# A change to a kernel

A Trainium2 kernel in raw Bass. Each change is traced through the code before it is run; then its result is given, and at the end why.

## The inputs

From the reference program:

~~~python
kernel_name = 'mk_decoder_preln_d2_seqx_r8_99a5a8'
~~~

The reference program's inputs, by name, type and shape:

~~~text
x: float32 [4, 256, 256]
ctx_2048: float32 [4, 256, 256]
itok_BxS_13_99985: int32 [4, 256]
L0_attn_Wqkv: float32 [256, 768]
L0_attn_Wo: float32 [256, 256]
L0_ffn_Wg: float32 [16, 256]
L0_ffn_W1: float32 [16, 176, 256]
L0_ffn_W3: float32 [16, 176, 256]
L0_ffn_W2: float32 [16, 256, 176]
L0_ffn_Ws1: float32 [352, 256]
L0_ffn_Ws3: float32 [352, 256]
L0_ffn_Ws2: float32 [256, 352]
L1_attn_w_qkv: float32 [768, 256]
L1_attn_w_proj: float32 [256, 256]
L1_ffn_w_gate: float32 [1024, 256]
L1_ffn_w_up: float32 [1024, 256]
L1_ffn_w_down: float32 [256, 1024]
L1_ffn_ln_weight: float32 [1024]
~~~

## The kernel

This version passes the check below. Parts that the changes do not touch are left out, as marked.

~~~python
from contextlib import ExitStack
import numpy as np
import concourse.bass as bass
from concourse import mybir
ALU = mybir.AluOpType
ACT = mybir.ActivationFunctionType
AX = mybir.AxisListType
F32 = mybir.dt.float32
F16 = mybir.dt.float16
BF16 = mybir.dt.bfloat16
I32 = mybir.dt.int32
U32 = mybir.dt.uint32
RADD = bass.bass_isa.ReduceOp.add
RMAX = bass.bass_isa.ReduceOp.max
P = 128
B, S, D = 4, 256, 256
T = B * S
KT = D // P
JT = S // P
# ... lines 20 to 22 left out
INTER, E0 = 176, 16
SHARED = 2 * INTER
MOE_ROWS = E0 * INTER + SHARED
MOE_TILES = -(-MOE_ROWS // P)
MOE_PAD = MOE_TILES * P
MOE_PAIRS = -(-MOE_TILES // 2)
E1, F1 = 4, 256
# ... lines 30 to 41 left out
ALL_MOE = B * MOE_PAIRS
MIXED = {it: (MOE_PAIRS * (it - 2), MOE_PAIRS) for it in range(2, 2 + B)}
MIXED[6] = (ALL_MOE, 2 * HASH_PAIRS)
MIXED[7] = (ALL_MOE + 2 * HASH_PAIRS, HASH_PAIRS)
MIXED[8] = (ALL_MOE + 3 * HASH_PAIRS, HASH_PAIRS)
def pair_of(n):
    return ("moe", n // MOE_PAIRS, n % MOE_PAIRS) if n < ALL_MOE else \
           ("hash", (n - ALL_MOE) // HASH_PAIRS, (n - ALL_MOE) % HASH_PAIRS)
# ... lines 50 to 57 left out
def tiles_of(n):
    return 1 if n < ALL_MOE and 2 * (n % MOE_PAIRS) + 1 == MOE_TILES else 2
# ... lines 60 to 67 left out
W_SLICES = 3 * B
# ... lines 69 to 91 left out
def gate_bank(n):
    return 4 + n % 2 if n < ALL_MOE else (4, 5, 1)[(n - ALL_MOE) % 3]
def up_bank(n):
    return 5 - n % 2 if n < ALL_MOE else gate_bank(n)
C_ID, C_QK, C_KQ, C_COS, C_SIN, C_SELH, C_PAD = 0, P, 2 * P, 3 * P, 3 * P + 32, 3 * P + 64, 3 * P + 80
C_COLS = C_PAD + 12
def constants():
    c = np.zeros((P, C_COLS), np.float32)
    r = np.arange(P)
    c[:, C_ID:C_ID + P] = np.eye(P)
    c[:, C_QK:C_QK + P] = np.where(r[None, :] > r[:, None], MASKED, 0.0)
    c[:, C_KQ:C_KQ + P] = np.where(r[:, None] > r[None, :], MASKED, 0.0)
    inv = (1.0 / np.float32(10000.0) ** (2.0 * np.arange(HD // 2, dtype=np.float32) / HD)).astype(np.float32)
    th = np.outer(np.arange(S, dtype=np.float32), inv).astype(np.float32)
    cos, sin = np.cos(th).astype(np.float32), np.sin(th).astype(np.float32)
    c[:, C_COS:C_COS + 32] = np.repeat(cos, 2, axis=1).reshape(JT, P, HD).transpose(1, 0, 2).reshape(P, 32)
    s2 = np.stack([-sin, sin], axis=-1).reshape(S, HD)
    c[:, C_SIN:C_SIN + 32] = s2.reshape(JT, P, HD).transpose(1, 0, 2).reshape(P, 32)
    for row in (0, 16, 64, 80):
# ... lines 111 to 129 stand in the diff
        def sb(name, shape, dt, at=None):
            size = int(np.prod(shape[1:])) * {F32: 4, F16: 2, BF16: 2, I32: 4}[dt]
            if at is None:
                at = cursor[0]
                cursor[0] += -(-size // 32) * 32
            t = nc.alloc_sbuf_tensor_at(name, shape, dt, offset=at)
            assert at + size <= nc.sbuf_usable_end, (name, at + size)
            return t
        def sig(name, per=1):
            return Signal(ctx.enter_context(nc.semaphore(name)), per)
        xs = sb("xs", [P, 2 * B, D], F32)
        cst = sb("cst", [P, C_COLS], F32)
        id16 = sb("id16", [P, P], F16)
# ... lines 143 to 150 left out
        c8 = sb("c8", [P, B, KT, D], F16)
        wt = sb("wt", [P, 3, TERN], F16, at=wt_at)
        assert cursor[0] >= wt_at + 3 * TERN * 2
        wt0 = sb("wt0", [P, TERN], F16)
        csw = sb("csw", [P, B, KT, 2], F32)
        ch = sb("ch", [P, B, KT, D], F16)
        cl = sb("cl", [P, B, KT, D], F16)
        wh = [sb(f"w{n}h", [P, W_COLS], F16) for n in (1, 3)]
        wl = [sb(f"w{n}l", [P, W_COLS], F16) for n in (1, 3)]
        w2h = sb("w2h", [P, W_COLS], F16)
        w2l = sb("w2l", [P, W_COLS], F16)
        stage_at = cursor[0]
        stage = sb("stage", [P, STAGES, W_SLICE], F32)
        w0s = sb("w0s", [P, 2080], F32, at=stage_at)
        hs = sb("hs", [P, 3, 512], F32, at=stage_at)
        hh = sb("hh", [P, 2, 512], F16, at=stage_at + 6144)
# ... lines 167 to 173 stand in the diff
        pk0 = sb("pk0", [P, 2, 2, 512], F32)
        pk1e = sb("pk1e", [P, 2, 512], F32)
        qst = sb("qst", [P, JT, H, 64], F16)
        kst = sb("kst", [P, JT, H, 64], F16)
# ... lines 178 to 186 left out
        yTh = sb("yTh", [P, KT, S], F16)
        yTl = sb("yTl", [P, KT, S], F16)
        ra_at = cursor[0]
# ... lines 190 to 209 left out
        qh = sb("qh", [P, JT, D], F16)
        qq = sb("qq", [P, JT, D], F16)
        lgt = sb("lgt", [P, JT, E0], F32)
        lnm = sb("lnm", [P, JT], F32)
        lex = sb("lex", [P, JT, E0], F32)
        lsm = sb("lsm", [P, JT], F32)
        lrc = sb("lrc", [P, JT], F32)
        prob = sb("prob", [P, JT, E0], F32)
# ... lines 218 to 220 left out
        gs = sb("gs", [P, JT, 4], F32)
        gs1 = sb("gs1", [P, JT, 4], F32)
        mk = sb("mk", [P, JT, 20], F32)
# ... lines 224 to 235 stand in the diff
        wms = sb("wms", [P, 5], F32)
        winv = sb("winv", [P, 5], F32)
        cam = sb("cam", [P, 16], F32)
# ... lines 239 to 242 left out
        w_at = stage_at - 6 * 2 * W_COLS
# ... lines 244 to 264 left out
        cd = sb("cd", [P, E1, KT, D], F32, at=w_at + 55616)
        ps = ctx.enter_context(nc.psum_tensor("ps", [P, 8, 512], F32))
        def bank16(n, dt=F16):
            return ps[:, n, :].bitcast(dt)
        ident = cst[:, C_ID:C_ID + P]
        def slice_of(q):
# ... lines 271 to 273 left out
            return (w1, w3, w2)[n][:, cols], high[:, cols], low[:, cols]
# ... lines 275 to 277 left out
        d_id = sig("d_id")
        d_wqkv = sig("d_wqkv")
        d_w0 = sig("d_w0")
# ... lines 281 to 286 stand in the diff
        d_out = sig("d_out", 16)
        k_pool = sig("k_pool")
        k_const = sig("k_const")
# ... lines 290 to 342 left out
        ctk_ok = sig("ctk_ok")
        lg_ex = sig("lg_ex")
        cw_T = sig("cw_T")
        cw_ok = sig("cw_ok")
        wst_hi = sig("wst_hi")
        wst_lo = sig("wst_lo")
        abs_ok = sig("abs_ok")
        p_step = sig("p_step")
        t_scale = sig("t_scale")
# ... lines 352 to 358 stand in the diff
        e_hi = sig("e_hi")
        e_lo = sig("e_lo")
        e_add = sig("e_add")
# ... lines 362 to 371 left out
        f_ev = sig("f_ev", 2)
        f_dn = sig("f_dn")
        f_add = sig("f_add")
# ... lines 375 to 380 stand in the diff
        xb = xs[:, :, :].rearrange("p (b j) d -> p b j d", b=B)
        order = [("head", 0), ("head", 1)]
        for it in range(ITS):
# ... lines 384 to 393 left out
        for it in range(ITS):
# ... lines 395 to 398 left out
        for it in range(ITS):
# ... lines 400 to 402 left out
        for it in range(ITS - 1):
# ... lines 404 to 407 left out
        def _(sp):
            sp.dma_start(xb[:, 0:1], x_v[:, 0:1]).then_inc(d_x.sem, 16)
            sp.dma_start(cst[:, :], const).then_inc(d_c.sem, 16)
            sp.dma_start(w0s[:, 0:KT * QKV], w0[:, 0:KT * QKV]).then_inc(d_wqkv.sem, 16)
            sp.dma_start(id16[:, :], ident16).then_inc(d_id.sem, 16)
            sp.dma_start(xb[:, 1:B], x_v[:, 1:B]).then_inc(d_rest.sem, 16)
            sp.dma_start(w0s[:, KT * QKV:2048], w0[:, KT * QKV:2048]).then_inc(d_w0.sem, 16)
# ... lines 415 to 431 stand in the diff
            with sp.Fori(0, B) as b:
                sp.wait_ge(f_add.sem, 2 * b + 2)
                sp.dma_start(out_v[:, bass.ds(b, 1)], xb[:, bass.ds(b, 1)]).then_inc(d_out.sem, 16)
            sp.wait_ge(d_out.sem, 16 * B)
        @block.gpsimd
        def _(g):
            def rsqrt_ln(kind, b):
# ... lines 439 to 448 left out
                if by_scalar(kind, b):
                    g.wait_ge(rstd_ok.sem, ln + 1)
                    g.tensor_tensor(nmr[:, ln % 2, :], nsh[:, ln % 2, :], rstd[:, ln % 2, :], ALU.mult).then_inc(shift_ok.sem, 1)
            def split_lo(q):
# ... lines 453 to 456 left out
                for a in range(0, W_SLICE, LOW_PIECE):
                    cols = slice(a, a + LOW_PIECE)
                    last = g.tensor_tensor(low[:, cols], stage[:, q % STAGES, cols], high[:, cols], ALU.subtract)
                last.then_inc(wst_lo.sem, 1)
            def limited(it, n):
                for par in range(2):
                    g.wait_ge(p_ok.sem, p_ok.at(it, 2 * n + par + 1))
                    part = pk1[n // 3][:, par, :].rearrange("p (h q) -> p h q", q=P) if n % 3 == 0 else \
# ... lines 465 to 470 stand in the diff
                ins.then_inc(p_step.sem, 1)
                g.wait_ge(p_step.sem, step[0])
            def ternary(n):
                g.wait_ge(abs_ok.sem, 2 * n + 3)
                stepped(g.partition_all_reduce(aall[:, 0:4], asum[:, 0:4], P, RADD))
                stepped(g.tensor_tensor(wsc[:, 0:1], aall[:, 0:1], aall[:, 1:2], ALU.add))
                if n == 0:
                    g.tensor_scalar(wms[:, 0:1], wsc[:, 0:1], 1.0 / (QKV * D), 1e-5, ALU.mult, ALU.max)
                    stepped(g.tensor_scalar(wms[:, 1:2], aall[:, 2:3], 1.0 / (D * D), 1e-5, ALU.mult, ALU.max))
                else:
                    stepped(g.tensor_scalar(wms[:, n + 1:n + 2], wsc[:, 0:1], 1.0 / (INNER * D), 1e-5, ALU.mult, ALU.max))
                ks = slice(0, 2) if n == 0 else slice(n + 1, n + 2)
                g.tensor_tensor(winv[:, ks], wms[:, ks], half[:, 2:2 + ks.stop - ks.start], ALU.pow).then_inc(t_scale.sem, 1)
                g.wait_ge(t_scale.sem, n + 1)
                parts = [(0, QKV * KT, 0), (QKV * KT, TERN, 1)] if n == 0 else [(0, TERN, n + 1)]
                w = tstage[:, :]
                for a, z, k in parts:
                    last = g.tensor_scalar(w[:, a:z], w[:, a:z], winv[:, k:k + 1], ROUND, ALU.mult, ALU.add)
                stepped(last)
                stepped(g.tensor_scalar(w, w, ROUND + 1.0, ROUND - 1.0, ALU.min, ALU.max))
                if n == 1:
                    g.wait_ge(lg_ok.sem, B)
                    g.wait_ge(xa_ok.sem, B)
                g.tensor_scalar(wt0[:, :] if n == 0 else wt[:, n - 1, :], w, -ROUND, 1.0, ALU.add, ALU.mult).then_inc(tern_q.sem, 1)
            def products(t, c):
# ... lines 496 to 501 left out
                g.tensor_tensor(fw[:, j, c * 512:(c + 1) * 512], fh[:, j, c * 512:(c + 1) * 512],
                                lnwb[:, c * 512:(c + 1) * 512], ALU.mult).then_inc(f_w.sem, 1)
# ... lines 504 to 512 left out
            def low_parts(it, j):
# ... lines 514 to 516 left out
                g.tensor_tensor(qst[:, j, :, 2 * HD:3 * HD], q, qst[:, j, :, 0:HD], ALU.subtract)
                g.tensor_tensor(kst[:, j, :, HD:2 * HD], k, kst[:, j, :, 0:HD], ALU.subtract).then_inc(qk_st.sem, 1)
            def cleared():
# ... lines 520 to 523 left out
                for vt in vts:
                    g.memset(vt[:, :, :, :], 0.0)
                g.memset(qst[:, :, :, 48:64], 0.0)
# ... lines 527 to 533 stand in the diff
            def context_maximum():
                g.wait_ge(c_amax.sem, 1)
                g.partition_all_reduce(cam2[:, :], cam[:, :], P, RMAX).then_inc(c_all.sem, 1)
            def context_split():
                g.wait_ge(c_hi.sem, 1)
                for b in range(B):
                    last = g.tensor_tensor(cl[:, b, :, :], cs[:, b, :, :], ch[:, b, :, :], ALU.subtract)
# ... lines 541 to 552 left out
            for q in range(7, W_SLICES):
                split_lo(q)
            low_parts(2, 0)
            low_parts(2, 1)
            rsqrt_ln("context", 1)
# ... lines 558 to 606 stand in the diff
            limited(6, 2)
            limited(6, 3)
            limited(6, 4)
            limited(6, 5)
            ternary(3)
# ... lines 612 to 644 left out
        def _(pe):
            def turn32(src, ready, value, bank=7):
                pe.wait_ge(ready, value)
                for kt in range(KT):
                    for j in range(JT):
                        mm = pe.transpose(ps[:, bank, kt * S + j * P:kt * S + (j + 1) * P],
                                          src[:, j, kt * P:(kt + 1) * P], ident)
                mm.then_inc(fT.sem, 1)
            def awake(bank, count):
                for _ in range(count):
                    pe.matmul(ps[:, bank, :], idb[:, :], selh[:, 0:4, :], start=True, stop=True, skip_group_check=True)
# ... lines 656 to 662 stand in the diff
                    for j in range(JT):
                        mm = pe.transpose(bank16(bank)[:, kt * S + j * P:kt * S + (j + 1) * P],
                                          src[:, j, kt * P:(kt + 1) * P], id16[:, :])
# ... lines 666 to 672 left out
            def unit(n):
                first = 8 * (n // 3)
                return ([first + 2 * i for i in range(4)], P) if n % 3 == 0 else \
                       ([first + 4 * (n % 3 - 1) + 2 * i for i in range(2)], S)
# ... lines 677 to 693 left out
            def scores_max(it, n):
# ... lines 695 to 697 left out
                if it == 0 and n == 0:
                    pe.wait_ge(k_const.sem, 1)
                    pe.wait_ge(k_pool.sem, 3)
# ... lines 701 to 716 left out
                first = max_bank(it, n)
                for par in range(2):
                    bank = ps[:, first + par, :].rearrange("p (h k) -> p h k", k=width)
# ... lines 720 to 734 left out
            def maxima_turned(it):
                pe.wait_ge(m_lo.sem, m_lo.at(it, 1))
                if 2 <= it <= B + 1:
                    pe.wait_ge(cw_ok.sem, it - 1)
# ... lines 739 to 742 left out
            def scores_exp(it, n):
# ... lines 744 to 753 left out
                first = exp_bank(it, n)
                for par in range(2):
                    if is_limited(it):
                        break
                    bank = ps[:, first + par, :].rearrange("p (h q) -> p h q", q=width)
# ... lines 759 to 822 left out
            def project(it, j):
                if it == ITS:
                    return
                if j == 0:
# ... lines 827 to 829 left out
                    if it == B:
                        pe.wait_ge(tern_q.sem, 1)
# ... lines 832 to 836 left out
                for bank, a, z in ((6, 0, 512), (7, 512, QKV)):
                    if it < B:
                        mm = three(ps[:, bank, 0:z - a], lh, ll, lambda kt: W(w0h, kt, a, z), lambda kt: W(w0l, kt, a, z))
                    else:
                        for kt in range(KT):
                            mm = pe.matmul(ps[:, bank, 0:z - a], lh(kt), wt0[:, kt * QKV + a:kt * QKV + z],
                                           start=(kt == 0), stop=(kt == 1))
                mm.then_inc(qkv_ok.sem, 1)
            def router_turned(it):
                pe.wait_ge(ctk_ok.sem, it)
# ... lines 847 to 853 stand in the diff
            def logits(b):
                pe.wait_ge(f_lo.sem, f_turn["router", b] + 1)
                s = slot_of("moe", b)
                for j in range(JT):
                    rows = slice(j * P, (j + 1) * P)
                    mm = three(ps[:, back_bank(b + 1), j * E0:(j + 1) * E0],
                               lambda kt: yah[:, s, kt, rows], lambda kt: yal[:, s, kt, rows],
                               lambda kt: WG(w0h, kt), lambda kt: WG(w0l, kt))
                mm.then_inc(lg_ok.sem, 1)
            def gate(n):
                kind, b, p = pair_of(n)
# ... lines 865 to 876 stand in the diff
                    pe.wait_ge(e_add.sem, turn - 2)
                    if turn == 2 * HASH_PAIRS + 2:
# ... lines 879 to 881 left out
                first_product(n, 0, gate_bank(n), e_a)
            def up(n):
# ... lines 884 to 890 stand in the diff
                s = slot_of(kind, b)
                for par in range(tiles_of(n)):
                    for m, (a, c) in enumerate(((0, 0), (0, 1), (1, 0))):
                        for kt in range(KT):
                            w = (wh, wl)[a][which][:, kt * MOE_PAD + (2 * p + par) * P:kt * MOE_PAD + (2 * p + par + 1) * P] \
                                if kind == "moe" else (ch, cl)[a][:, p, kt, par * P:(par + 1) * P]
# ... lines 897 to 912 stand in the diff
                if kind == "moe":
                    pe.wait_ge(e_lo.sem, n + 1)
                    if p == 0 and b:
                        pe.wait_ge(xm_ok.sem, b)
                    bank, first, final = 1, p == 0, n + 1 == pairs_upto(kind, b)
                    terms = [(hh[:, n % 2], w2h), (hh[:, n % 2], w2l), (hl[:, n % 2], w2h)]
                else:
                    pe.wait_ge(e_hb.sem, n + 1)
                    if n == ALL_MOE:
                        pe.wait_ge(d_cd.sem, 16)
                    bank, first, final = gate_bank(n), True, True
                    terms = [(hs[:, n % 3], None)]
                for par in range(last + 1):
                    for j in range(JT):
                        for m, (inner, w) in enumerate(terms):
                            w = cd[:, p, par, :] if w is None else w[:, (2 * p + par) * D:(2 * p + par + 1) * D]
                            mm = pe.matmul(ps[:, bank, j * D:(j + 1) * D],
                                           inner[:, par * S + j * P:par * S + (j + 1) * P], w,
                                           start=(first and par == 0 and j == 0 and m == 0),
                                           stop=(final and par == last and m + 1 == len(terms)),
                                           skip_group_check=True)
                mm.then_inc(e_dn.sem, 1)
            def gates(it, k):
                if k < MIXED.get(it, (0, 0))[1]:
                    gate(MIXED[it][0] + k)
            def ups(it, k):
                if k < MIXED.get(it, (0, 0))[1]:
# ... lines 940 to 947 stand in the diff
                if is_mixture(it):
                    down(MIXED[it][0] + MOE_PAIRS - 1)
            def gate_up(t, c):
# ... lines 951 to 954 left out
                if u == 0:
                    pe.wait_ge(tern_q.sem, 4)
# ... lines 957 to 970 left out
            def rounded_turned(b):
                bank = rounded_bank(b)
# ... lines 973 to 1265 left out
        def _(act):
            first_cols = KT * QKV
            def first_weights_high(part):
                cols = (slice(0, first_cols), slice(first_cols, 2080))[part]
                act.wait_ge((d_wqkv, d_w0)[part].sem, (16, 32)[part])
                act.activation(w0h[:, cols], w0s[:, cols], ACT.Copy).then_inc(w0_hi.sem, 1)
            def masks_made():
# ... lines 1273 to 1276 left out
                act.activation(selh[:, :, :], cst[:, C_SELH:C_SELH + H, None].to_broadcast([P, H, P]),
                               ACT.Copy).then_inc(k_const.sem, 1)
            def context_high():
                act.wait_ge(d_ctx.sem, 16)
                act.activation(ch[:, :, :, :], cs[:, :, :, :], ACT.Copy).then_inc(c_hi.sem, 1)
# ... lines 1282 to 1295 left out
            def split_hi(kind, b, dst, bank=7):
                act.wait_ge(fT.sem, f_turn[kind, b] + 1)
                act.activation(dst, ps[:, bank, :].rearrange("p (k t) -> p k t", k=KT), ACT.Copy).then_inc(f_hi.sem, 1)
            def output_high(it):
                split_hi("output", it, yTh[:, :, :])
            def rounded_rows(kind, b):
# ... lines 1302 to 1311 left out
                act.activation(dst[:, :, :], qf[:, :, :], ACT.Copy, bias=-ROUND).then_inc(ready.sem, 1)
            def quantised(kind, b, bank=7):
                act.wait_ge(q_T.sem, q_turn[kind, b] + 1)
                act.activation(yTh[:, :, :], bank16(bank)[:, 0:KT * S].rearrange("p (k t) -> p k t", k=KT),
                               ACT.Copy).then_inc(q_ev.sem, 1)
# ... lines 1317 to 1323 left out
            def stacks(it, j):
                if it == ITS:
                    return
                if it == 0 and j == 0:
                    act.wait_ge(k_pool.sem, 3)
# ... lines 1329 to 1337 left out
            def turned_queries(it, u):
# ... lines 1339 to 1341 left out
                act.activation(qTs[it % 2][:, 4 * u:4 * u + 4, :], bank16(6)[:, :].rearrange("p (a t) -> p a t", a=4),
                               ACT.Copy).then_inc(st_a.sem, 1)
            def turned_keys(it, u):
# ... lines 1345 to 1347 left out
                act.activation(kTs[it % 2][:, 4 * u:4 * u + 4, :], bank16(7)[:, :].rearrange("p (a t) -> p a t", a=4),
                               ACT.Copy).then_inc(st_d.sem, 1)
            def turned(it, h):
                act.wait_ge(av_ok.sem, av_ok.at(it, 2 * h + 2))
                act.activation(oTs[:, :, :], ps[:, 0, :].rearrange("p (g t) -> p g t", g=2), ACT.Copy).then_inc(oT_ok.sem, 1)
# ... lines 1353 to 1357 left out
            def maxima_turned(it):
                act.wait_ge(m_T.sem, m_T.at(it, 1))
                act.activation(mT[:, :], bank16(0, BF16)[:, 0:S], ACT.Copy).then_inc(m_ok.sem, 1)
            def exponentials(it, n):
# ... lines 1362 to 1364 left out
                for par in range(2):
                    dst = pk1[n // 3][:, par, :] if n % 3 == 0 else pk0[:, n % 3 - 1, par, :]
                    act.activation(dst, ps[:, exp_bank(it, n) + par, :], ACT.Exp,
# ... lines 1368 to 1372 left out
                    quantised("head", it)
            def router_exp(b):
                act.wait_ge(lg_d.sem, b + 1)
# ... lines 1376 to 1382 stand in the diff
                    act.wait_ge(c_done.sem, 1)
                    act.wait_ge(c_lo.sem, 1)
                act.activation(slice_of(q)[1], stage[:, q % STAGES, :], ACT.Copy).then_inc(wst_hi.sem, 1)
# ... lines 1386 to 1393 left out
            def silu_of(n):
                act.wait_ge(e_a.sem, n + 1)
                if n >= 3:
                    act.wait_ge(e_lo.sem if n - 3 < ALL_MOE else e_dn.sem, n - 2)
# ... lines 1398 to 1404 stand in the diff
                act.activation(hh[:, n % 2, 0:w], hs[:, n % 3, 0:w], ACT.Copy).then_inc(e_hi.sem, 1)
            def sil(it, k):
                first, count = MIXED.get(it, (0, 0))
                if k and is_mixture(it):
                    inner_high(first + k - 1)
                if k < count:
                    silu_of(first + k)
            def high_left(it):
                if is_mixture(it):
                    inner_high(MIXED[it][0] + MOE_PAIRS - 1)
            def rounded_turned(b):
                act.wait_ge(fr_T.sem, b + 1)
                act.activation(fyT[:, b % 2, :, :], bank16(rounded_bank(b))[:, 0:KT * S].rearrange("p (k t) -> p k t", k=KT),
                               ACT.Copy).then_inc(fr_ev.sem, 1)
# ... lines 1419 to 1437 left out
            def down(t):
                for c in range(2):
                    act.wait_ge(f_qT.sem, f_qT.at(t, c + 1))
                    act.activation(fqT[:, t % 2, 4 * c:4 * c + 4, :],
                                   ps[:, FFN_TURN + c, :].rearrange("p (c t) -> p c t", c=4),
                                   ACT.Copy, bias=-ROUND).then_inc(f_ev.sem, 1)
# ... lines 1444 to 1625 left out
        def _(dve):
            start, count = [0], [0]
            def link(ins):
                count[0] += 1
                ins.then_inc(v_step.sem, 1)
                dve.wait_ge(v_step.sem, start[0] + count[0])
            TT, TS = dve.tensor_tensor, dve.tensor_scalar
# ... lines 1633 to 1655 left out
            def normalised(kind, b, dst=y, own=True):
# ... lines 1657 to 1664 left out
                for j in range(JT):
                    last = TS(dst[:, j, :], tile_of(b % B, j), mv[:, ln % 2, j, 0:1], rstd[:, ln % 2, j:j + 1],
                              ALU.subtract, ALU.mult)
# ... lines 1668 to 1671 left out
                return xs[:, 2 * b + j, :]
            def constants_made():
                dve.wait_ge(d_c.sem, 16)
# ... lines 1675 to 1681 stand in the diff
                for e in range(1, E1):
                    last = TS(tge[:, :, e], tkf[:, :], float(e * (VOCAB // E1)), None, ALU.is_ge)
                link(last)
                TT(toh[:, :, :], tge[:, :, 0:E1], tge[:, :, 1:E1 + 1], ALU.subtract).then_inc(t_ok.sem, 1)
            def first_weights_low(part):
                a, z = ((0, KT * QKV), (KT * QKV, 2080))[part]
                dve.wait_ge(w0_hi.sem, part + 1)
                TT(w0l[:, a:z], w0s[:, a:z], w0h[:, a:z], ALU.subtract).then_inc(w0_lo.sem, 1)
# ... lines 1690 to 1709 left out
            def split_lo(kind, b, dst, high, bank=7):
                dve.wait_ge(f_hi.sem, f_turn[kind, b] + 1)
                TT(dst, ps[:, bank, :].rearrange("p (k t) -> p k t", k=KT), high, ALU.subtract).then_inc(f_lo.sem, 1)
# ... lines 1713 to 1715 left out
            def int8(kind, b, src, scales):
# ... lines 1717 to 1725 left out
                TS(sc[:, 0:2], ri[:, 0:2], 127.0, None, ALU.mult).then_inc(r_sc.sem, 1)
            def low_parts(it, j):
# ... lines 1728 to 1733 left out
                TT(kst[:, j, :, HD:2 * HD], k, kst[:, j, :, 0:HD], ALU.subtract).then_inc(qk_st.sem, 1)
            def maximum(it, n):
# ... lines 1736 to 1738 left out
                first = 8 * (n // 3) + (4 * (n % 3 - 1) if n % 3 else 0)
# ... lines 1740 to 1774 left out
            def queries_keys(it, j):
# ... lines 1776 to 1778 left out
                if it < B:
# ... lines 1780 to 1788 left out
                    TT(rr[:, j, :], rA[:, :], rB[:, :], ALU.add).then_inc(rope_ok.sem, 1)
                else:
                    TS(rr[:, j, :], ps[:, 6, :], scalh[:, it % 2, j:j + 1], None, ALU.mult).then_inc(rope_ok.sem, 1)
                dve.wait_ge(rope_ok.sem, rope_ok.at(it, j + 1))
            def router_scores(b):
# ... lines 1794 to 1796 left out
                TT(lgt[:, :, :], lg, lnm[:, :, None].to_broadcast([P, JT, E0]), ALU.add).then_inc(lg_d.sem, 1)
            def router_groups(b):
# ... lines 1799 to 1810 left out
                link(TT(gs[:, :, :], gm[:, :, 0:4], gr[:, :, 0:4], ALU.is_gt))
                link(TS(gs1[:, :, :], gs[:, :, :], -1.0, None, ALU.add))
            def router_experts(b):
                for j in range(JT):
                    last = TT(cw[:, j, :].rearrange("p (g e) -> p g e", g=4), prob[:, j, :].rearrange("p (g e) -> p g e", g=4),
                              gs[:, j, :, None].to_broadcast([P, 4, 4]), ALU.mult)
                link(last)
                for j in range(JT):
                    last = TT(mk[:, j, 0:E0].rearrange("p (g e) -> p g e", g=4), cw[:, j, :].rearrange("p (g e) -> p g e", g=4),
                              gs1[:, j, :, None].to_broadcast([P, 4, 4]), ALU.add)
                link(last)
                for j in range(JT):
                    last = dve.max(tt[:, j, :], mk[:, j, 0:E0])
                link(last)
                link(dve.tensor_copy(tt[:, :, 4:8], mk[:, :, 16:20]))
# ... lines 1826 to 1845 stand in the diff
                TT(hl[:, n % 2, 0:w], hs[:, n % 3, 0:w], hh[:, n % 2, 0:w], ALU.subtract).then_inc(e_lo.sem, 1)
            def own_added(n):
                kind, b, p = pair_of(n)
                turn = n - ALL_MOE
# ... lines 1850 to 1854 left out
                for j in range(JT):
                    last = dve.scalar_tensor_tensor(tile_of(b, j), ps[:, gate_bank(n), j * D:(j + 1) * D],
                                                    toh[:, 2 * b + j, p:p + 1], tile_of(b, j), ALU.mult, ALU.add)
                last.then_inc(e_add.sem, 1)
                dve.wait_ge(e_add.sem, turn + 1)
            def hb(it, k):
                first, count = MIXED.get(it, (0, 0))
                if k and is_mixture(it) and not (k == 8 and it < B):
                    inner_low(first + k - 1)
# ... lines 1864 to 1871 stand in the diff
                    own_added(first + k - 1)
            def experts_added(b):
                dve.wait_ge(e_dn.sem, pairs_upto("moe", b))
                TT(xj(b), xj(b), ps[:, 1, :].rearrange("p (j d) -> p j d", j=JT), ALU.add).then_inc(xm_ok.sem, 1)
                dve.wait_ge(xm_ok.sem, b + 1)
            def mixture_ended(it):
                if is_mixture(it):
                    inner_low(MIXED[it][0] + MOE_PAIRS - 1)
# ... lines 1880 to 1889 left out
            def inner(t, c):
# ... lines 1891 to 1895 left out
                dve.scalar_tensor_tensor(fh[:, j, cols], ps[:, ffn_banks(t, c)[1], :], gg[:, b % 2, 1, j:j + 1],
                                         fs[:, j, cols], ALU.mult, ALU.mult).then_inc(f_h.sem, 1)
# ... lines 1898 to 1901 left out
            def rounded(t):
# ... lines 1903 to 1910 left out
                TS(gd[:, one], gc[:, one], 127.0, rms[:, one], ALU.mult, ALU.mult).then_inc(f_g.sem, 1)
            def added(t):
                b, j = divmod(t, 2)
                dve.wait_ge(f_dn.sem, t + 1)
                dve.scalar_tensor_tensor(tile_of(b, j), ps[:, ffn_out_bank(t), 0:D], gf[:, j:j + 1], tile_of(b, j),
                                         ALU.mult, ALU.add).then_inc(f_add.sem, 1)
# ... lines 1917 to 2049 left out
            def output_added(b):
                dve.wait_ge(att_ok.sem, b + 1)
                TT(xj(b), xj(b), ps[:, 6, :].rearrange("p (j d) -> p j d", j=JT), ALU.add).then_inc(x_ok.sem, 1)
# ... lines 2053 to 2069 left out
            def context_added(b):
# ... lines 2071 to 2075 left out
                TT(xj(b), xj(b), rr[:, :, D:2 * D], ALU.add).then_inc(x_ok.sem, 1)
# ... lines 2077 to 2080 left out
            def ternary_added(it):
                b = it - B
                dve.wait_ge(att_ok.sem, it + 1)
                for j in range(JT):
                    last = dve.scalar_tensor_tensor(tile_of(b, j), ps[:, out_bank(it), j * D:(j + 1) * D], scal[:, j:j + 1],
                                                    tile_of(b, j), ALU.mult, ALU.add)
                last.then_inc(xt_ok.sem, 1)
                dve.wait_ge(xt_ok.sem, b + 1)
            moments_of("head", 0)
            constants_made()
# ... lines 2091 to 2097 stand in the diff
                low_parts(0, j)
            maximum(0, 0)
            moments_of("head", 1)
            for n in range(1, 6):
                maximum(0, n)
            maxima_low(0)
            first_norm(1)
# ... lines 2105 to 2110 stand in the diff
            last = ITS - 1
            rounded_norm(0)
            hb(last, 0)
# ... lines 2114 to 2118 left out
            inner(0, 0)
# ... lines 2120 to 2122 left out
            inner(0, 1)
# ... lines 2124 to 2179 left out
def kernel(x, ctx_2048, itok_BxS_13_99985, L0_attn_Wqkv, L0_attn_Wo, L0_ffn_Wg, L0_ffn_W1, L0_ffn_W3, L0_ffn_W2,
# ... lines 2181 to 2184 left out
    def rows(w):
        w = np.asarray(w)
        return np.ascontiguousarray(w.reshape(-1, P, w.shape[1]).transpose(1, 0, 2).reshape(P, -1))
    def padded(w):
# ... lines 2189 to 2194 stand in the diff
    arrays = {
        "x": np.asarray(x),
        "tok": np.ascontiguousarray(np.asarray(itok_BxS_13_99985).reshape(2 * B, P).T),
# ... lines 2198 to 2209 stand in the diff
            for n, a in arrays.items()}
    out = nc.dram_tensor("out_x", (B, S, D), F32, kind="ExternalOutput").ap()
    decoder(nc, out=out, **args)
    r = _run(nc, [{f"in_{n}": a for n, a in arrays.items()}], core_ids=[0])
    return r.results[0]["out_x"]
~~~

## The check

Each version is built for the chip and then run in the instruction-level simulator with its race detector on. The run must end, and the outputs must be finite and agree with the reference within bounds. A version can fail by a data race, a semaphore race, a deadlock, NaN or inf, wrong values, a read of memory that it has not written, or a refusal by the build. The simulator fills memory that was never written with NaN and refuses most reads of bytes that still belong to an earlier tile.

## Change 1, to the kernel above

~~~diff
--- before.py
+++ after.py
@@ -111,19 +111,21 @@
         c[row:row + 16, C_SELH:C_SELH + 16] = np.eye(16)
     c[:, C_PAD:C_PAD + 12] = -np.arange(2, 14, dtype=np.float32)
     return c
-def selection():
-    sel0 = np.zeros((P, MOE_PAD), np.float16)
-    for e in range(E0):
-        sel0[e, e * INTER:(e + 1) * INTER] = 1
-        sel0[16 + e, e * INTER:(e + 1) * INTER] = 1
-    sel0[32, E0 * INTER:MOE_ROWS] = 1
-    return sel0
+SHARE_PAIRS = E0 // 2
+MASKED_PAIRS = SHARE_PAIRS + (INTER - P) // 8 // 2
+def inner_order():
+    rows = [e * INTER + r for e in range(E0) for r in range(P)]
+    for t in range((INTER - P) // 8):
+        rows += [e * INTER + P + 8 * t + r for r in range(8) for e in range(E0)]
+    return rows + list(range(E0 * INTER, MOE_PAD))
+def share_turn(n):
+    return MASKED_PAIRS * (n // MOE_PAIRS) + min(n % MOE_PAIRS, MASKED_PAIRS)
 class Signal:
     def __init__(self, sem, per):
         self.sem, self.per = sem, per
     def at(self, turn, k):
         return turn * self.per + k
-def decoder(nc, x, tok, w0, wg, ctxT, w1, w3, w2, tern, lnw, const, ident16, sel0, out):
+def decoder(nc, x, tok, w0, wg, ctxT, w1, w3, w2, tern, lnw, const, ident16, out):
     ctx = ExitStack()
     with ctx:
         cursor = [-(-nc.sbuf_base // 32) * 32]
@@ -167,7 +169,12 @@
         hl = sb("hl", [P, 2, 512], F16)
         tstage = sb("tstage", [P, TERN], F32, at=stage_at + 8192)
         absj = sb("absj", [P, 1024], BF16, at=stage_at + 16384)
-        sels = sb("sels", [P, MOE_PAD], F16)
+        shs_at = cursor[0]
+        shs = sb("shs", [P, 3, 2 * S], F32)
+        ones = sb("ones", [P, JT, P], F16, at=shs_at)
+        tge = sb("tge", [P, 2 * B, E1 + 1], F32, at=stage_at + 18432)
+        tkf = sb("tkf", [P, 2 * B], F32, at=stage_at + 18432 + 160)
+        toh = sb("toh", [P, 2 * B, E1], F32, at=stage_at + 18432 + 192)
         yah = sb("yah", [P, 3, KT, S], F16)
         yal = sb("yal", [P, 3, KT, S], F16)
         qTs, kTs = zip(*[(sb(f"qT{n}", [P, H // 2, S], F16), sb(f"kT{n}", [P, H // 2, S], F16)) for n in range(2)])
@@ -224,12 +231,9 @@
         tt = sb("tt", [P, JT, 8], F32)
         mr = sb("mr", [P, JT, 20], F32)
         cw = sb("cw", [P, JT, E0], F32)
-        ctk = sb("ctk", [P, JT, P], F16)
-        cT = sb("cT", [P, T], F16)
+        ctk = sb("ctk", [P, JT, P], F32)
+        cT = sb("cT", [P, 2, S], F32)
         tki = sb("tki", [P, 2 * B], I32)
-        tkf = sb("tkf", [P, 2 * B], F32)
-        tge = sb("tge", [P, 2 * B, E1 + 1], F32)
-        toh = sb("toh", [P, 2 * B, E1], F32)
         asum = sb("asum", [P, 8], F32)
         aall = sb("aall", [P, 8], F32)
         wsc = sb("wsc", [P, 5], F32)
@@ -281,6 +285,8 @@
         d_ctx = sig("d_ctx")
         d_sel = sig("d_sel")
         d_wst = [sig(f"d_wst{n}", 16) for n in range(STAGES)]
+        d_sh = [sig(f"d_sh{n}", 16) for n in range(3)]
+        d_shw = sig("d_shw", 16)
         d_ts = sig("d_ts", 16)
         d_lnw = sig("d_lnw")
         d_cd = sig("d_cd")
@@ -352,7 +358,6 @@
         tern_q = sig("tern_q")
         e_a = sig("e_a")
         e_b = sig("e_b")
-        e_c = sig("e_c")
         e_sil = sig("e_sil")
         e_hb = sig("e_hb")
         e_hc = sig("e_hc")
@@ -375,6 +380,7 @@
         fr_ok = sig("fr_ok")
         fr_T = sig("fr_T")
         fr_ev = sig("fr_ev")
+        shares = nc.dram_tensor("shares", (B, E0 * S), F32, kind="Internal").ap()
         block = ctx.enter_context(nc.Block())
         x_v = x.rearrange("b (j p) d -> p b j d", p=P)
         out_v = out.rearrange("b (j p) d -> p b j d", p=P)
@@ -415,17 +421,31 @@
             sp.dma_start(w0s[:, 2048:2080], wg).then_inc(d_w0.sem, 16)
             sp.dma_start(cs[:, :, :, :], ctxT).then_inc(d_ctx.sem, 16)
             sp.dma_start(tki[:, :], tok).then_inc(d_sel.sem, 16)
-            sp.dma_start(sels[:, :], sel0).then_inc(d_sel.sem, 16)
             sp.wait_ge(w0_lo.sem, 2)
             for q in range(W_SLICES):
                 if q >= STAGES:
                     sp.wait_ge(wst_lo.sem, q - STAGES + 1)
                 sp.dma_start(stage[:, q % STAGES, :], slice_of(q)[0]).then_inc(d_wst[q % STAGES].sem, 16)
-            sp.wait_ge(wst_lo.sem, W_SLICES)
-            for n in range(4):
-                if n:
-                    sp.wait_ge(tern_q.sem, n)
+            def ternary(n):
+                sp.wait_ge(*((tern_q.sem, n) if n else (wst_lo.sem, W_SLICES)))
                 sp.dma_start(tstage[:, :], tern[:, n * TERN:(n + 1) * TERN]).then_inc(d_ts.sem, 16)
+            def shares_out(b):
+                sp.wait_ge(cw_ok.sem, b + 1)
+                sp.dma_start(shares[b].rearrange("(e t) -> e t", e=E0), cT[0:E0, b % 2, :]).then_inc(d_shw.sem, 16)
+                sp.wait_ge(d_shw.sem, 16 * b + 16)
+            def shares_in(b, p):
+                u = SHARE_PAIRS * b + p
+                if u >= 3:
+                    sp.wait_ge(e_hc.sem, share_turn(MOE_PAIRS * ((u - 3) // SHARE_PAIRS) + (u - 3) % SHARE_PAIRS) + 1)
+                sp.dma_start(shs[:, u % 3, :], shares[b:b + 1, 2 * S * p:2 * S * (p + 1)].to_broadcast([P, 2 * S])).then_inc(
+                    d_sh[u % 3].sem, 16)
+            ternary(0)
+            for b in range(B):
+                shares_out(b)
+                for p in range(SHARE_PAIRS):
+                    shares_in(b, p)
+                    if (b, p) in ((1, 3), (2, 7), (3, 3)):
+                        ternary(b)
             sp.wait_ge(xm_ok.sem, B)
             sp.dma_start(cd[:, :, :, :], ctxT).then_inc(d_cd.sem, 16)
             sp.dma_start(lnwb[:, :], lnw[None, :].to_broadcast([P, INNER])).then_inc(d_lnw.sem, 16)
@@ -465,6 +485,18 @@
                         pk0[:, n % 3 - 1, par, :].rearrange("p (h q) -> p h q", q=S)[:, :, 0:P]
                     g.affine_select(part, part, [[0, 4 if n % 3 == 0 else 2], [1, P]], ALU.is_ge, 0.0, base=0,
                                     channel_multiplier=-1).then_inc(pm_ok.sem, 1)
+            def times_share(n):
+                kind, b, p = pair_of(n)
+                g.wait_ge(e_sil.sem, n + 1)
+                mine = hs[:, n % 3, :].rearrange("p (k t) -> p k t", k=2)
+                if p < SHARE_PAIRS:
+                    u = SHARE_PAIRS * b + p
+                    g.wait_ge(d_sh[u % 3].sem, 16 * (u // 3) + 16)
+                    share = shs[:, u % 3, :].rearrange("p (k t) -> p k t", k=2)
+                else:
+                    g.wait_ge(cw_ok.sem, b + 1)
+                    share = cT[:, b % 2, None, :].to_broadcast([P, 2, S])
+                g.tensor_tensor(mine, mine, share, ALU.mult).then_inc(e_hc.sem, 1)
             step = [0]
             def stepped(ins):
                 step[0] += 1
@@ -527,7 +559,7 @@
                 g.memset(kst[:, :, :, 48:64], 0.0)
                 g.memset(asum[:, :], 0.0)
                 g.memset(mtok[:, :, :, :], 0.0)
-                g.memset(ctk[:, :, :], 1.0).then_inc(k_pool.sem, 1)
+                g.memset(ones[:, :, :], 1.0).then_inc(k_pool.sem, 1)
                 g.wait_ge(k_pool.sem, 1)
                 for vt in vts:
                     g.memset(vt[:, :, :, HD:HD + 1], 1.0).then_inc(k_pool.sem, 1)
@@ -558,49 +590,93 @@
             rsqrt_ln("head", 3)
             rsqrt_ln("router", 1)
             limited(2, 0)
+            times_share(0)
             limited(2, 1)
+            times_share(1)
+            times_share(2)
             limited(2, 2)
+            times_share(3)
             limited(2, 3)
+            times_share(4)
             limited(2, 4)
             limited(2, 5)
             ternary(0)
             low_parts(3, 0)
             low_parts(3, 1)
+            times_share(5)
+            times_share(6)
+            times_share(7)
             rsqrt_ln("context", 2)
+            times_share(8)
+            times_share(9)
+            times_share(10)
             limited(3, 0)
+            times_share(13)
             rsqrt_ln("head", 4)
             rsqrt_ln("router", 2)
             limited(3, 1)
+            times_share(14)
+            times_share(15)
             limited(3, 2)
+            times_share(16)
             limited(3, 3)
+            times_share(17)
             limited(3, 4)
             limited(3, 5)
             low_parts(4, 0)
             low_parts(4, 1)
+            times_share(18)
+            times_share(19)
+            times_share(20)
             rsqrt_ln("context", 3)
+            times_share(21)
+            times_share(22)
+            times_share(23)
             limited(4, 0)
+            times_share(26)
             rsqrt_ln("head", 5)
             rsqrt_ln("router", 3)
             limited(4, 1)
+            times_share(27)
+            times_share(28)
             limited(4, 2)
+            times_share(29)
             limited(4, 3)
+            times_share(30)
             limited(4, 4)
             limited(4, 5)
             ternary(1)
             low_parts(5, 0)
             low_parts(5, 1)
+            times_share(31)
+            times_share(32)
+            times_share(33)
+            times_share(34)
             rsqrt_ln("tail", 0)
+            times_share(35)
+            times_share(36)
             limited(5, 0)
+            times_share(39)
             rsqrt_ln("head", 6)
             limited(5, 1)
+            times_share(40)
+            times_share(41)
             limited(5, 2)
+            times_share(42)
             limited(5, 3)
+            times_share(43)
             limited(5, 4)
             limited(5, 5)
             ternary(2)
             low_parts(6, 0)
             low_parts(6, 1)
+            times_share(44)
+            times_share(45)
+            times_share(46)
+            times_share(47)
             rsqrt_ln("tail", 1)
+            times_share(48)
+            times_share(49)
             limited(6, 0)
             rsqrt_ln("head", 7)
             limited(6, 1)
@@ -656,7 +732,7 @@
             def awake_first(bank, count):
                 pe.wait_ge(k_pool.sem, 1)
                 for _ in range(count):
-                    pe.matmul(ps[:, bank, 0:2 * P], ctk[:, 0, :], ctk[:, :, :], start=True, stop=True, skip_group_check=True)
+                    pe.matmul(ps[:, bank, 0:2 * P], ones[:, 0, :], ones[:, :, :], start=True, stop=True, skip_group_check=True)
             def turn16(src, ready, value, bank=7):
                 pe.wait_ge(ready.sem, value)
                 for kt in range(KT):
@@ -847,7 +923,7 @@
                 if not is_mixed(it):
                     pe.wait_ge(mx_ok.sem, mx_ok.at(it + 1, 12))
                 for j in range(JT):
-                    mm = pe.transpose(bank16(0)[:, j * P:(j + 1) * P], ctk[:, j, :], id16[:, :])
+                    mm = pe.transpose(ps[:, 0, j * P:(j + 1) * P], ctk[:, j, :], ident)
                 mm.then_inc(cw_T.sem, 1)
             def router_norm_turned(b):
                 turn32(yr, ya_ok.sem, ya_turn["router", b] + 1, bank=0)
@@ -865,12 +941,11 @@
                 turn = n - ALL_MOE
                 if n == 0:
                     pe.wait_ge(wst_lo.sem, W_SLICES)
-                    pe.wait_ge(d_sel.sem, 32)
                 if kind == "moe":
                     if n:
                         pe.wait_ge(e_hb.sem, n)
                 elif turn < 2:
-                    pe.wait_ge(e_hc.sem, ALL_MOE)
+                    pe.wait_ge(e_hb.sem, ALL_MOE)
                 elif turn == 2:
                     pe.wait_ge(xm_ok.sem, B)
                 else:
@@ -884,7 +959,7 @@
                 kind, b, p = pair_of(n)
                 if kind == "moe":
                     if n:
-                        pe.wait_ge(e_hc.sem, n)
+                        pe.wait_ge(e_sil.sem, n)
                     first_product(n, 1, up_bank(n), e_b)
             def first_product(n, which, bank, ready):
                 kind, b, p = pair_of(n)
@@ -897,16 +972,6 @@
                             mm = pe.matmul(ps[:, bank, par * S:(par + 1) * S], w, (yah, yal)[c][:, s, kt, :],
                                            start=(m == 0 and kt == 0), stop=(m == 2 and kt == KT - 1))
                 mm.then_inc(ready.sem, 1)
-            def spread(n):
-                kind, b, p = pair_of(n)
-                if kind == "hash":
-                    return
-                pe.wait_ge(e_sil.sem, n + 1)
-                for par in range(tiles_of(n)):
-                    mm = pe.matmul(ps[:, gate_bank(n), par * S:(par + 1) * S],
-                                   sels[:, (2 * p + par) * P:(2 * p + par + 1) * P],
-                                   cT[:, b * S:(b + 1) * S], start=True, stop=True)
-                mm.then_inc(e_c.sem, 1)
             def down(n):
                 kind, b, p = pair_of(n)
                 last = tiles_of(n) - 1
@@ -940,8 +1005,6 @@
                     up(MIXED[it][0] + k)
             def outs(it, k):
                 first, count = MIXED.get(it, (0, 0))
-                if k < count:
-                    spread(first + k)
                 if 0 < k <= count and (k < MOE_PAIRS or not is_mixture(it)):
                     down(first + k - 1)
             def down_left(it):
@@ -1376,7 +1439,9 @@
                 act.activation(lex[:, :, :], lgt[:, :, :], ACT.Exp).then_inc(lg_ex.sem, 1)
             def router_turned(b):
                 act.wait_ge(cw_T.sem, b + 1)
-                act.activation(cT[:, b * S:(b + 1) * S], bank16(0)[:, 0:S], ACT.Copy).then_inc(cw_ok.sem, 1)
+                if b >= 2:
+                    act.wait_ge(e_hc.sem, MASKED_PAIRS * (b - 1))
+                act.activation(cT[:, b % 2, :], ps[:, 0, 0:S], ACT.Copy).then_inc(cw_ok.sem, 1)
             def slices(q):
                 act.wait_ge(d_wst[q % STAGES].sem, 16 * (q // STAGES) + 16)
                 if q == 6:
@@ -1398,7 +1463,7 @@
                 w = tiles_of(n) * S
                 act.activation(hs[:, n % 3, 0:w], ps[:, gate_bank(n), 0:w], ACT.Silu).then_inc(e_sil.sem, 1)
             def inner_high(n):
-                act.wait_ge(e_hc.sem, n + 1)
+                act.wait_ge(e_hb.sem, n + 1)
                 if n >= 2:
                     act.wait_ge(e_dn.sem, n - 1)
                 w = tiles_of(n) * S
@@ -1675,7 +1740,7 @@
                 dve.tensor_copy(gm[:, :, 4:12], cst[:, None, C_PAD:C_PAD + 8].to_broadcast([P, JT, 8]))
                 dve.tensor_copy(mk[:, :, 16:20], cst[:, None, C_PAD:C_PAD + 4].to_broadcast([P, JT, 4]))
             def token_experts():
-                dve.wait_ge(d_sel.sem, 32)
+                dve.wait_ge(d_sel.sem, 16)
                 dve.memset(tge[:, :, 0:1], 1.0)
                 dve.memset(tge[:, :, E1:E1 + 1], 0.0)
                 link(dve.tensor_copy(tkf[:, :], tki[:, :]))
@@ -1826,20 +1891,21 @@
                 for j in range(JT):
                     last = dve.match_replace(mr[:, j, :], tt[:, j, :], mk[:, j, :], 0.0)
                 link(last)
-                link(TT(cw[:, :, :], mk[:, :, 0:E0], mr[:, :, 0:E0], ALU.subtract))
-                link(dve.tensor_copy(ctk[:, :, 0:E0], cw[:, :, :]))
-                TT(ctk[:, :, E0:2 * E0], cw[:, :, :], ctk[:, :, 0:E0], ALU.subtract).then_inc(ctk_ok.sem, 1)
+                if b:
+                    dve.wait_ge(cw_T.sem, b)
+                for j in range(JT):
+                    last = TT(ctk[:, j, :].rearrange("p (r e) -> p r e", e=E0), mk[:, j, None, 0:E0].to_broadcast([P, 8, E0]),
+                              mr[:, j, None, 0:E0].to_broadcast([P, 8, E0]), ALU.subtract)
+                last.then_inc(ctk_ok.sem, 1)
             def times_up(n):
-                dve.wait_ge(e_sil.sem, n + 1)
                 if n < ALL_MOE:
                     dve.wait_ge(e_b.sem, n + 1)
+                if n < ALL_MOE and n % MOE_PAIRS < MASKED_PAIRS:
+                    dve.wait_ge(e_hc.sem, share_turn(n) + 1)
+                else:
+                    dve.wait_ge(e_sil.sem, n + 1)
                 w = tiles_of(n) * S
                 TT(hs[:, n % 3, 0:w], hs[:, n % 3, 0:w], ps[:, up_bank(n), 0:w], ALU.mult).then_inc(e_hb.sem, 1)
-            def times_share(n):
-                dve.wait_ge(e_hb.sem, n + 1)
-                dve.wait_ge(e_c.sem, n + 1)
-                w = tiles_of(n) * S
-                TT(hs[:, n % 3, 0:w], hs[:, n % 3, 0:w], ps[:, gate_bank(n), 0:w], ALU.mult).then_inc(e_hc.sem, 1)
             def inner_low(n):
                 dve.wait_ge(e_hi.sem, n + 1)
                 w = tiles_of(n) * S
@@ -1864,8 +1930,7 @@
                 if k < count:
                     times_up(first + k)
             def hc(it, k):
-                if MIXED.get(it, (ALL_MOE, 0))[0] < ALL_MOE and k < MIXED[it][1]:
-                    times_share(MIXED[it][0] + k)
+                return
             def own(it, k):
                 first, count = MIXED.get(it, (0, 0))
                 if first >= ALL_MOE and 0 < k <= count:
@@ -2091,7 +2156,6 @@
             first_weights_low(0)
             first_low(0)
             queries_keys(0, 0)
-            token_experts()
             context_amax()
             queries_keys(0, 1)
             for j in range(JT):
@@ -2105,6 +2169,7 @@
             for it in range(B):
                 phase_a(it)
                 phase_b0(it)
+            token_experts()
             for it in range(B, ITS - 1):
                 phase_a(it)
                 phase_b1(it)
@@ -2189,6 +2254,7 @@
         w = np.concatenate([np.asarray(a) for a in w])
         return np.concatenate([w, np.zeros((MOE_PAD - MOE_ROWS, w.shape[1]), w.dtype)])
     ctx = np.asarray(ctx_2048)
+    inner = inner_order()
     w1 = padded([np.asarray(L0_ffn_W1).reshape(E0 * INTER, D), L0_ffn_Ws1])
     w3 = padded([np.asarray(L0_ffn_W3).reshape(E0 * INTER, D), L0_ffn_Ws3])
     w2 = padded([np.asarray(L0_ffn_W2).transpose(0, 2, 1).reshape(E0 * INTER, D), np.asarray(L0_ffn_Ws2).T])
@@ -2198,12 +2264,12 @@
         "w0": np.concatenate([rows(L0_attn_Wqkv), rows(L0_attn_Wo)], axis=1),
         "wg": rows(np.asarray(L0_ffn_Wg).T),
         "ctxT": np.ascontiguousarray(ctx.transpose(0, 2, 1).reshape(B, KT, P, D).transpose(2, 0, 1, 3)),
-        "w1": rows(w1.T), "w3": rows(w3.T), "w2": rows(w2),
+        "w1": rows(w1[inner].T), "w3": rows(w3[inner].T), "w2": rows(w2[inner]),
         "tern": np.concatenate([rows(np.asarray(L1_attn_w_qkv).T), rows(np.asarray(L1_attn_w_proj).T),
                                 rows(np.asarray(L1_ffn_w_gate).T), rows(np.asarray(L1_ffn_w_up).T),
                                 rows(np.asarray(L1_ffn_w_down).T)], axis=1),
         "lnw": np.asarray(L1_ffn_ln_weight),
-        "const": constants(), "ident16": np.eye(P, dtype=np.float16), "sel0": selection(),
+        "const": constants(), "ident16": np.eye(P, dtype=np.float16),
     }
     nc = _bacc.Bacc("TRN2", target_bir_lowering=False, num_devices=1, dynamic_dma_scratch_size=1024)
     args = {n: nc.dram_tensor(f"in_{n}", a.shape, mybir.dt.from_np(a.dtype), kind="ExternalInput").ap()
~~~

### Trace

1. Hunks in order.
   - `selection()` goes; `inner_order`, `share_turn`, `SHARE_PAIRS` and `MASKED_PAIRS` come.
   - `sels` goes; `shs` comes with `ones` over its start. `tge`, `tkf` and `toh` move to `stage_at + 18432`. `ctk` and `cT` become F32.
   - `d_sh[3]` and `d_shw` come, `e_c` goes, and a DRAM tensor `shares` is added.
   - SP gets `shares_out`, `shares_in` and interleaved `ternary` loads.
   - Gpsimd gets `times_share` calls; its memset goes to `ones`.
   - PE: fp32 transpose of `ctk`, new waits in `gate` and `up`, `spread` removed.
   - Act: `cT[:, b % 2, :]` with an `e_hc` wait; `inner_high` waits on `e_hb`.
   - DVE: `token_experts` waits for 16 and runs later, `ctk` is written in one step, `times_up` waits on `e_hc`, and `times_share` goes.
   - Host: w1, w3 and w2 rows are permuted.

2. Row order. MOE_ROWS = 16·176 + 352 = 3168, so there are 25 tiles, MOE_PAD = 3200 and MOE_PAIRS = 13. SHARE_PAIRS = 8 and MASKED_PAIRS = 8 + 48//8//2 = 11. Tiles 0 to 15 hold one expert each; pair p reads `shares` columns 512p to 512p+511, experts 2p and 2p+1. Tiles 16 to 21 put expert q % 16 on partition q, and `ctk` repeats the 16 experts 8 times, so `cT` matches. Pairs 11 and 12 hold shared and pad rows, with no share. All three weights take the same order, so the values agree.

3. Space. `shs` takes 6144 bytes against 6400 for `sels`; `ctk` grows by 512; the three moved tensors free 320; `cT` stays at 2048. The net is 64 bytes less. TERN is 2048 (8192 bytes), so `tstage` ends at 16384, and `absj` spans 16384 to 18432, exactly below `tge`. `tge`, `tkf` and `toh` end at 18752. `W_SLICE` is 3·6400/12 = 1600 columns, 6400 bytes; three stages would give 19200. The value of STAGES is left out.

4. Does `token_experts` overwrite a staged slice? It now follows the loop over `range(B)`. By then DVE has run `times_up(0)`, which waits on `e_b`. `up(0)` follows `gate(0)`, and that waits for `wst_lo` = W_SLICES. The slices are finished.

5. Is `ones` still read when shares land on slot 0? The printed reader is PE's `awake_first`, and no call of it is printed. `shares_in(0, 0)` follows `cw_ok`, which follows `cw_T` on PE. The Trainium skill's TensorE page states that matmuls complete in program order, so any such reads ahead of that are over.

6. PSUM banks without `spread`. `gate(1)` writes bank 5, read by `times_up(0)`, after `e_hb` 1. `up(1)` writes bank 4, read by `silu_of(0)`, after `e_sil` 1. The first hash gates wait for `e_hb` = 52, which covers banks 4 and 5. No overlap remains there.

7. `cT` double use. For b = 2 Act waits for `e_hc` ≥ 11, the whole count of sample 0, including pairs 8 to 10 that read `cT[:, 0]`. The DMA out of that half ended earlier, since SP waits on `d_shw` before `shares_in`. Operands of `times_share` are all in SBUF, legal for gpsimd. Act's exact place for `router_turned` is left out.

8. Count of `e_hc`. The calls are 0–10, 13–23, 26–36 and 39–49, so 44 increments. `times_up(13)` waits for 11 + 0 + 1 = 12, the value that `times_share(13)` gives. `times_up(49)` waits for 33 + 10 + 1 = 44. These match.

9. SP order against gpsimd order. `shares_in(b, p)` has u = 8b + p and waits until the use of u − 3 is over. The loop runs `ternary(b)` after (1,3), (2,7) and (3,3), and `ternary(n)` first does `sp.wait_ge(tern_q.sem, n)`. Could that wait stand in front of a share that gpsimd needs before it can raise `tern_q`?
   - At (1,3): u = 11 waits for `share_turn(13)` + 1 = 12. Then `tern_q` ≥ 1 comes from gpsimd's `ternary(0)`, which stands before `times_share(5)`. It is already done.
   - At (2,7): u = 23 waits for `share_turn(30)` + 1 = 26 − 4 + 4 + 1 = 27. Then `tern_q` ≥ 2 comes from gpsimd's `ternary(1)`, after `times_share(30)` and before `times_share(31)`. All eight shares of sample 2 are already issued, so it passes.
   - At (3,3): u = 27 waits for u = 24, which is n = 39: 33 + 0 + 1 = 34. Then SP waits for `tern_q` ≥ 3, given by gpsimd's `ternary(2)`.

10. The sum written inside the middle case, 26 − 4 + 4, was clumsy: `share_turn(30)` is 11·2 + 4 = 26, plus 1 is 27. The result stands.

11. The last case followed through. Gpsimd's order there is `times_share(42)`, `limited(5, 3)`, `times_share(43)`, `limited(5, 4)`, `limited(5, 5)`, `ternary(2)`. For n = 43, b = 3 and p = 4 < 8, so u = 28. It waits on `d_sh[1]` for 16·9 + 16 = 160. Increments of that semaphore come from u = 1, 4, 7, ..., 25: nine transfers, 144. The tenth is `shares_in(3, 4)`, which SP issues only after `ternary(3)` passes `tern_q` ≥ 3.

12. Does anything else raise `tern_q` to 3? The printed increment is one per call of gpsimd's `ternary`, four calls in all, and PE's last wait is for 4. Calls 0 and 1 give 2. The third stands behind `times_share(43)` in the same in-order stream. SP waits for gpsimd, and gpsimd waits for SP's next transfer. No timing breaks this cycle.

13. Forecast: the data placement, banks and buffer reuse close where printed. The cycle SP `ternary(3)` → gpsimd `ternary(2)` → `times_share(43)` → `shares_in(3, 4)` is certain on every schedule, with `d_sh[1]` stuck at 144 of 160 and `tern_q` at 2 of 3. The run should not end.

Verdict before the run: it deadlocks (chance of passing: 3 in 100).

### Result

The version deadlocked.

~~~text
DeadlockException: Deadlock detected!
simulate(): machine quiescent with 21 timeline(s) still parked — deadlock:
  core 0 I-281: parked on SemWait { wait: SyncWait { sync_type: semaphore, id: 183, ant_name: Some("tern_q"), wait_mode: sem_ge_imm, wait_value: Some(3), wait_reg: None }, receive_overhead_ns: 0 }
  core 0 I-4493: parked on SemWait { wait: SyncWait { sync_type: semaphore, id: 158, ant_name: Some("pm_ok"), wait_mode: sem_ge_imm, wait_value: Some(46), wait_reg: None }, receive_overhead_ns: 12 }
  core 0 I-6672: parked on SemWait { wait: SyncWait { sync_type: semaphore, id: 147, ant_name: Some("st_T"), wait_mode: sem_ge_imm, wait_value: Some(25), wait_reg: None }, receive_overhead_ns: 8 }
  core 0 I-757: parked on SemWait { wait: SyncWait { sync_type: semaphore, id: 112, ant_name: Some("d_sh1"), wait_mode: sem_ge_imm, wait_value: Some(160), wait_reg: None }, receive_overhead_ns: 35 }
[cut]
~~~

## Trying a fix

Steps 11 and 12 hold: `tern_q` at 3 is SP's wait in `ternary(3)`, `d_sh1` at 160 is gpsimd's in `times_share(43)`, and `pm_ok` at 46 fits the `limited(5, 4)` queued behind it. The added tuple's `(3, 3)` is at fault; `shares_in(3, 4)` has to precede that load.

~~~diff
--- before.py
+++ after.py
@@ -445,5 +445,5 @@
                 for p in range(SHARE_PAIRS):
                     shares_in(b, p)
-                    if (b, p) in ((1, 3), (2, 7), (3, 3)):
+                    if (b, p) in ((1, 3), (2, 7), (3, 7)):
                         ternary(b)
             sp.wait_ge(xm_ok.sem, B)
~~~

The last transfer before the load, u = 31, waits for the use of u = 28: `share_turn(43)` + 1 = 38, raised before gpsimd's `ternary(2)`. Every share is then issued before SP waits for `tern_q` 3, and gpsimd's `ternary(3)` comes after `times_share(49)`. Semaphore totals and space stay the same. The risk is a fault in left-out lines of passes 6 to 8, where the moved `tge`, `tkf` and `toh` are used, which the deadlock may have hidden. Chance of passing: 82 in 100.

The patched version passed the check.

The run confirms that every wait is met with this order; it was not run on a chip. The patch cures the fault by moving one load behind four share transfers, giving up only its issue ahead of them. `(3, 4)` would also break the cycle by the printed order. The forecast places `tge` and `tkf` in passes 6 to 8: the printed uses stand in `token_experts()`, called right after the `for it in range(B):` loop; only `toh` is read in `own_added`.

## Why change 1 failed

One engine's stream runs in order, so an SP transfer cannot pass an SP wait ahead of it. Before the change, SP's `tern` loads stood in a loop with no share transfers, and `times_share` ran on DVE with shares from `spread` on PE, so nothing that gpsimd had to finish before it raised `tern_q` to a value needed a transfer behind SP's wait for that value.

A chip would hang too (not run): the waits cannot be met, a cause that the Trainium skill's page on debugging hangs names.

The trace in hindsight. The forecast was right, by the real cause. Step 11 decided it: it set the count that `times_share(43)` wants against the transfers that can come first. Step 12 closed the cycle by showing that only two `tern_q` increments can precede it.

Steps 8 and 9 hold on a recount: 44 increments of `e_hc` in all, and waits for 27 at (2, 7) and 34 for u = 27.

Step 3 left the value of STAGES open, and step 7 left open where Act calls `router_turned`. The patched version passed with those lines unchanged, so the check objects to neither.

To carry over. When loads that wait on different consumers are interleaved on one issuing queue, take each inserted wait and find the instruction that satisfies it. Then check that every transfer needed before that instruction, by its own engine or by an engine it waits on, is issued ahead of the wait, for each loop trip separately, since here two of three placements were sound.
